# A change to a kernel

A Trainium2 kernel in raw Bass. Each change is traced through the code before it is run; then its result is given, and at the end why.

## The inputs

The reference program's inputs, by name, type and shape:

~~~text
x: float32 [64, 128, 128]
ctx_2048: float32 [64, 77, 256]
mask_S_fk1: float32 [128]
mask_S_fk0: float32 [128]
L0_xattn_wq: float32 [128, 128]
L0_xattn_wk: float32 [256, 32]
L0_xattn_wv: float32 [256, 32]
L0_xattn_wo: float32 [128, 128]
L0_xattn_norm_w: float32 [128]
L1_xattn_Wq: float32 [128, 1024]
L1_xattn_Wk: float32 [256, 1024]
L1_xattn_Wv: float32 [256, 1024]
L1_xattn_Wo: float32 [1024, 128]
L1_xattn_bo: float32 [128]
L1_xattn_token_indices_A: int32 [2]
L1_xattn_token_indices_B: int32 [2]
L2_xattn_wq: float32 [128, 128]
L2_xattn_wk: float32 [256, 32]
L2_xattn_wv: float32 [256, 32]
L2_xattn_wo: float32 [128, 128]
L2_xattn_norm_w: float32 [128]
L3_xattn_Wq: float32 [128, 1024]
L3_xattn_Wk: float32 [256, 1024]
L3_xattn_Wv: float32 [256, 1024]
L3_xattn_Wo: float32 [1024, 128]
L3_xattn_bo: float32 [128]
L3_xattn_token_indices_A: int32 [2]
L3_xattn_token_indices_B: int32 [2]
~~~

## The kernel

This version passes the check below. Parts that the changes do not touch are left out, as marked.

~~~python
from contextlib import ExitStack
import numpy as np
import concourse.bass as bass
from concourse import mybir
ALU = mybir.AluOpType
ACT = mybir.ActivationFunctionType
AX_X = mybir.AxisListType.X
F32 = mybir.dt.float32
F16 = mybir.dt.float16
BF16 = mybir.dt.bfloat16
I32 = mybir.dt.int32
P = 128
H = 16
EPS = 1e-5
SUPPRESS = 20.0
STREAMS = 8
LAYERS = 4
SLOTS = STREAMS * LAYERS
PAIRS = SLOTS // 2
PLACES = [0, 7, 16, 23]
ITEMS = [next((st, la, int(2 * st + PLACES[la] >= SLOTS)) for st in range(STREAMS) for la in range(LAYERS)
              if (2 * st + PLACES[la]) % SLOTS == j) for j in range(SLOTS)]
HI, LO = 0, 1
def build(nc, x_d, ctx_d, mask_a_d, mask_b_d, gqa_w, mha_w, out_d):
    B, T, D = x_d.shape
    S, C = ctx_d.shape[1:]
    KC = C // P
    GD = D // H
    KVG = gqa_w[0]["wk"].shape[1] // GD
    R = H // KVG
    INNER = mha_w[0]["Wq"].shape[1]
    MD = INNER // H
# ... lines 33 to 35 left out
    BANK = 512
# ... lines 37 to 41 left out
    W_V = 64.0
# ... lines 43 to 47 left out
    def stream(j):
        return ITEMS[j % SLOTS][0]
    def layer(j):
        return ITEMS[j % SLOTS][1]
# ... lines 52 to 59 left out
    def exists(it, j):
        return not isinstance(it, int) or 0 <= round_of(it, j) < NIT
    HEADS_G = BANK // (2 * S)
    HALF = H // 2
    G_CHUNKS = [(h, min(a + HALF, h + HEADS_G)) for a in (0, HALF) for h in range(a, a + HALF, HEADS_G)]
    V_CHUNKS = [(n, n + BANK) for n in range(0, INNER, BANK)]
    HEADS_O = 7
    O_PARTS = [(0, 2 * HEADS_O), (2 * HEADS_O, H)]
# ... lines 68 to 79 stand in the diff
        "q_raw": g_each, "q_hi": g_each, "q_mix": g_each,
        "sg_raw": g_each, "ms": g_each, "rstd": g_each, "sg_max": g_each, "sg_sub": times(2, g_each),
# ... lines 82 to 101 stand in the diff
            return sum(per[:j]) - sum(late[:j]) + k if it == 0 else 0
        if isinstance(it, int) and it == NIT:
            return it * sum(per) - sum(late) + sum(late[:j]) + k
        return it * sum(per) - sum(late) + sum(per[:j]) + k
# ... lines 106 to 111 left out
    BLOCK_HEADS = [(c * P // S, min(HS, (c + 1) * P) - 1) for c in range(BLOCKS)]
    BLOCK_HEADS = [(h0, last // S + 1) for h0, last in BLOCK_HEADS]
    PIECE = [sum(h1 - h0 for h0, h1 in BLOCK_HEADS[:c]) for c in range(BLOCKS + 1)]
# ... lines 115 to 120 stand in the diff
        lead = 2 * n + 1 if stream(2 * n + 1) % 2 == 0 else 2 * n + 3
        first = NG // 2 if lead == 2 * n + 1 else 0
        return lead, range(first, first + NG // 2)
    def item_before(it, j):
        return next((i for i in (j - 1, j - 2) if exists(it, i)), None)
# ... lines 126 to 133 stand in the diff
    assert RING_START[PAIRS] % RING == 0
    def ring_bank(n, use):
        return (RING_START[n % PAIRS] + ring_uses(n).index(use)) % RING
    def ring_before(it, n, use):
        order = [u for q in range(n - 3, n + 1) for u in ring_uses(q)]
# ... lines 139 to 145 stand in the diff
    def ring_free(it, n, use):
# ... lines 147 to 149 left out
        kind, j, k = last
        if kind == "ym" and layer(j) == LAYERS - 1:
            return "out", at("out", it, j, 1)
        if kind in ("yg", "ym"):
            name = "xm_f32" if kind == "yg" else "xg_f32"
# ... lines 155 to 161 stand in the diff
            return ctx.enter_context(nc.sbuf_tensor(name, shape, dt))
# ... lines 163 to 165 left out
            return ctx.enter_context(nc.semaphore(name))
# ... lines 167 to 173 stand in the diff
        norm_w = sb("norm_w", [P, 2], F32)
# ... lines 175 to 190 left out
        st_go = in_arena(2 * D, F32).rearrange("p (n d) -> p n d", n=2)
# ... lines 192 to 206 left out
        p_tm = in_arena(2 * H * T, F16).rearrange("p (k a h t) -> p k a h t", k=2, a=2, t=T)
# ... lines 208 to 210 left out
        o_t = in_arena(2 * NOC * T, F16).rearrange("p (a c t) -> p a c t", a=2, t=T)
        ident = sb("ident", [P, P], F32)
        ident_y = sb("ident_y", [P, P], F32)
        log_w = sb("log_w", [P, 1], F32)
        ones = sb("ones", [P, 1], F32)
        minus_half = sb("minus_half", [P, 1], F32)
        part_i = sb("part_i", [P, 1], I32)
        part_f = sb("part_f", [P, 1], F32)
        bits_i = sb("bits_i", [P, 3], I32)
# ... lines 220 to 231 left out
        bias_l = sb("bias_l", [P, P], BF16)
# ... lines 233 to 240 stand in the diff
        x_sq = [sb(f"x_sq{n}", [P, T], F32) for n in range(STREAMS)]
# ... lines 242 to 244 left out
        piece_mask = sb("piece_mask", [P, PIECE[-1]], F16)
# ... lines 246 to 258 stand in the diff
        q_hi = sb("q_hi", [P, R, T], F16)
        q_mix = sb("q_mix", [P, R, T], F16)
# ... lines 261 to 264 left out
        ring = ps("ring", [P, RING, BANK])
# ... lines 266 to 274 left out
        sems = {name: sem(name) for name in PER_ITEM}
# ... lines 276 to 282 left out
        consts_pool = sem("consts_pool")
        pool_step = sem("pool_step")
        dve_step = sem("dve_step")
        ident_ready = sem("ident_ready")
        split_gqa = sem("split_gqa")
        split_vo = sem("split_vo")
        dve_ready = sem("dve_ready")
# ... lines 290 to 293 left out
        NB = len(prep_banks)
# ... lines 295 to 300 left out
        def _(sp):
# ... lines 302 to 345 left out
            def turn_m(it, m, half):
# ... lines 347 to 349 left out
                if exists(it, m - 2):
                    sp.wait_ge(sems["om_raw"], at("om_raw", it, m - 2, 2))
                    sp.nop(nofuse=True)
                    sp.wait_ge(sems[name], at(name, it, m - 2, 16))
# ... lines 354 to 359 stand in the diff
                if exists(it, m - 2):
# ... lines 361 to 368 left out
                sp.wait_ge(sems["x_in"], at("x_in", it, e, 1))
                sp.dma_start(x_nat[st][:, :], x_d[n * STREAMS + st, :, :]).then_inc(load_x[st], 16)
                sp.wait_ge(sems["ct_raw"], at("ct_raw", it, e, 1))
                sp.dma_start(ctx_nat[st][:, :], ctx_d[n * STREAMS + st, :, :]).then_inc(load_c[st], 16)
            def store(it, m):
                sp.wait_ge(sems["out"], at("out", it, m, 1))
# ... lines 375 to 380 stand in the diff
                if layer(g + 4) == 0 and exists(it, g + 4) and exists(it + 1, g + 4):
                    load(it, g + 4)
                if layer(m - 6) == LAYERS - 1 and exists(it, m - 6):
                    store(it, m - 6)
# ... lines 385 to 392 stand in the diff
# ... lines 393 to 401 left out
        def _(pool):
            pool.memset(ident[:, :], 0.0).then_inc(pool_step, 1)
            pool.wait_ge(pool_step, 1)
            pool.affine_select(out=ident[:, :], in_=ident[:, :], compare_op=ALU.not_equal, fill=1.0, base=0,
                               pattern=[[-1, P]], channel_multiplier=1).then_inc(ident_ready, 1)
            pool.memset(ones[:, :], 1.0).then_inc(consts_pool, 1)
            pool.memset(minus_half[:, :], -0.5).then_inc(consts_pool, 1)
            pool.iota(part_i[:, :], pattern=[[0, 1]], base=0, channel_multiplier=1).then_inc(consts_pool, 1)
            pool.iota(key_i[:, :], pattern=[[1, S]], base=0, channel_multiplier=0).then_inc(consts_pool, 1)
            pool.iota(flat_i[:, :], pattern=[[P, BLOCKS]], base=0, channel_multiplier=1).then_inc(consts_pool, 1)
            pool.iota(head_i[:, :], pattern=[[S, H + 1]], base=0, channel_multiplier=0).then_inc(consts_pool, 1)
# ... lines 413 to 417 left out
            pool.memset(zeros[:, :], 0.0).then_inc(consts_pool, 1)
            pool.memset(picks[:, :], 0.0).then_inc(pool_step, 1)
# ... lines 420 to 432 stand in the diff
                             ident[0:S, 0:S].unsqueeze(1).to_broadcast([S, H, S])).then_inc(consts_pool, 1)
            pool.wait_ge(load_small, 16 * SMALL_LOADS)
            def x_parts(it, j):
                st, x = stream(j), "xg_" if is_gqa(j) else "xm_"
# ... lines 437 to 439 left out
                else:
                    n = layer(j) // 2
                    pool.tensor_tensor(x_b[st][:, :], x_f[st][:, :], bo[:, n:n + 1].to_broadcast([P, T]), ALU.add).then_inc(sems["xb"], 1)
# ... lines 443 to 448 stand in the diff
                pool.tensor_tensor(rstd[:, r:r + 1], ms[:, r:r + 1], minus_half[:, :], ALU.pow).then_inc(sems["rstd"], 1)
# ... lines 450 to 461 left out
                pool.wait_ge(sems["kv_lo"], at("kv_lo", it, g, 1))
# ... lines 463 to 467 left out
            def pack_values(it, g):
                pool.wait_ge(sems["vp_copy"], at("vp_copy", it, g, 1))
                if exists(it, g - 4):
                    pool.wait_ge(sems["og_raw"], at("og_raw", it, g - 4, 1))
                pool.tensor_tensor(v_packed[g // 2 % 2][:, :, :, :].rearrange("p n a d -> p n (a d)"), v_all[:, :, :],
                                   piece_mask[:, :].unsqueeze(2).to_broadcast([P, PIECE[-1], 2 * VW]), ALU.mult).then_inc(sems["vp"], 1)
            def low_out(it, m):
                pool.wait_ge(sems["o_hi"], at("o_hi", it, m, 1))
# ... lines 476 to 496 stand in the diff
# ... lines 497 to 507 left out
        def _(act):
            def high(out, in_, scale):
                return act.activation(out, in_, ACT.Copy, scale=scale)
# ... lines 511 to 523 left out
            for n in range(2):
                high(gq_s[:, n, HI], st_gq[:, n, :], W_GQA).then_inc(split_gqa, 1)
                high(gk_s[:, n, HI], st_gk[:, n], W_GQA).then_inc(split_gqa, 1)
                for r in range(R):
                    high(wq_r[n][:, HI, r], st_gq[:, n, :].rearrange("p (g r a d) -> p r g a d", g=KVG, r=R, a=1)[:, r].to_broadcast([P, KVG, 4, GD]), W_GQA).then_inc(split_gqa, 1)
                for kc in range(KC):
# ... lines 530 to 536 stand in the diff
                b = ring_bank(n, ("ct", g, 0))
                act.wait_ge(sems["ct_raw"], at("ct_raw", it, g, 1))
                act.wait_ge(sems["xg_f32"], at("xg_f32", it, g, 1))
                high(ctx_t[stream(g)][:, HI], ring[:, b, CT_IN].rearrange("p (k s) -> p k s", s=S), 1.0).then_inc(sems["ct_hi"], 1)
# ... lines 541 to 544 left out
                    act.wait_ge(sems["kv_lo"], at("kv_lo", it, g - 2, 1))
# ... lines 546 to 554 left out
                    act.wait_ge(sems["vp"], at("vp", it, g - 2, 1))
                high(v_all[:, :, :].rearrange("p n d -> p (n d)"), ring[:, b, 0:PIECE[-1] * 2 * VW], 1.0).then_inc(sems["vp_copy"], 1)
            def folded(it, n, m, k):
                b, (h0, h1) = ring_bank(n, ("g", m, k)), G_CHUNKS[k]
                act.wait_ge(sems["g_raw"], at("g_raw", it, m, k + 1))
                if k == 0 and exists(it, m - 6):
                    act.wait_ge(sems["sm_raw"], at("sm_raw", it, m - 6, 3))
                high(g_s[m // 4 % 2][:, HI, :, h0:h1, :].rearrange("p t h s -> p h t s"),
                     ring[:, b, 0:(h1 - h0) * 2 * S].rearrange("p (h t s) -> p h t s", t=2, s=S), 1.0).then_inc(sems["g_hi"], 1)
# ... lines 564 to 572 stand in the diff
                act.wait_ge(sems["q_raw"], at("q_raw", it, g, 1))
                if exists(it, g - 2):
                    act.wait_ge(sems["q_mix"], at("q_mix", it, g - 2, 1))
                high(q_hi[:, :, :], ring[:, b, :].rearrange("p (r t) -> p r t", t=T), 1.0).then_inc(sems["q_hi"], 1)
# ... lines 577 to 589 left out
            def high_g(it, g, k):
                a, e = G_COLS[k]
                act.wait_ge(sems["pg_exp"], at("pg_exp", it, g, k + 1))
                if exists(it, g - 2):
                    act.wait_ge(sems[f"turned_g{k}"], at(f"turned_g{k}", it, g - 2, 16))
                high(p_sg[k][:, HI, 0:e - a], probs_flat[:, a:e], 1.0).then_inc(sems["pg_hi"], 1)
            def exponential_m(it, m, k):
                hs = slice(k * HALF, (k + 1) * HALF)
                act.wait_ge(sems["sm_sub"], at("sm_sub", it, m, k + 1))
# ... lines 599 to 607 left out
            def high_out(it, m):
                act.wait_ge(sems["om_norm"], at("om_norm", it, m, 2))
# ... lines 610 to 623 stand in the diff
                act.wait_ge(stored[st], 16 * (round_of(it, m) + 1))
                high(y_out[st][:, :], ring[:, b, 0:D], Y_SCALE).then_inc(sems["out"], 1)
            def pair(it, n):
                g, m = 2 * n, 2 * n + 1
                lead, chunks = fold_work(n)
                if exists(it, lead):
                    folded(it, n, lead, chunks[0])
                    folded(it, n, lead, chunks[1])
# ... lines 632 to 641 stand in the diff
                if exists(it, g):
# ... lines 643 to 664 stand in the diff
# ... lines 665 to 673 left out
        def _(dve):
            def low(out, in_, scale, hi):
                return dve.scalar_tensor_tensor(out=out, in0=in_, scalar=scale, in1=hi, op0=ALU.mult, op1=ALU.subtract)
# ... lines 677 to 753 left out
            def split_gqa_weights():
                NSPLIT = 5 + R + KC
                for n in range(2):
# ... lines 757 to 761 left out
                    for kc in range(KC):
# ... lines 763 to 769 stand in the diff
# ... lines 770 to 784 left out
                dve.wait_ge(sems["ct_raw"], at("ct_raw", it, g, 1))
# ... lines 786 to 788 left out
                dve.wait_ge(sems["ct_hi"], at("ct_hi", it, g, 1))
                low(ctx_t[st][:, LO], ring[:, b, CT_IN].rearrange("p (k s) -> p k s", s=S), 1.0, ctx_t[st][:, HI]).then_inc(sems["ct_lo"], 1)
            def keys_values(it, n, g):
                v, b = v_gqa[g // 2 % 2], ring_bank(n, ("kv", g, 0))
                dve.wait_ge(sems["kv_hi"], at("kv_hi", it, g, 1))
                if exists(it, g - 2):
                    dve.wait_ge(sems["kb"], at("kb", it, g - 2, 1))
                mixed(k_mix[:, :], k_hi[:, :], minus_low[:, 0:1], ring[:, b, 0:S])
                low(v[0:S, :, LO, 0:GD], ring[0:S, b, V_COL:V_COL + VGROUPS * GD].rearrange("p (g d) -> p g d", d=GD), 1.0,
                    v[0:S, :, HI, 0:GD]).then_inc(sems["kv_lo"], 1)
            def queries(it, n, g):
                b = ring_bank(n, ("q", g, 0))
                dve.wait_ge(sems["q_hi"], at("q_hi", it, g, 1))
                mixed(q_mix[:, :, :], q_hi[:, :, :], minus_low[:, 1:2], ring[:, b, :].rearrange("p (r t) -> p r t", t=T)).then_inc(sems["q_mix"], 1)
            def folded(it, n, m, k):
                b, (h0, h1) = ring_bank(n, ("g", m, k)), G_CHUNKS[k]
                dve.wait_ge(sems["g_hi"], at("g_hi", it, m, k + 1))
                both = [g_s[m // 4 % 2][:, i, :, h0:h1, :].rearrange("p t h s -> p h t s") for i in (HI, LO)]
                dve.tensor_tensor(both[LO], ring[:, b, 0:(h1 - h0) * 2 * S].rearrange("p (h t s) -> p h t s", t=2, s=S),
# ... lines 808 to 816 stand in the diff
                dve.tensor_scalar(ms[:, r:r + 1], sc_flat[:, SS_COL:SS_COL + 1], SS_MUL, SS_ADD, ALU.mult, ALU.add).then_inc(sems["ms"], 1)
# ... lines 818 to 824 stand in the diff
                                  ALU.subtract).then_inc(done, 1)
            def shifted_free(it, j, k):
                before = item_before(it, j)
# ... lines 828 to 830 left out
            def shift_g(it, g, k):
                dve.wait_ge(sems["sg_max"], at("sg_max", it, g, 1))
# ... lines 833 to 839 stand in the diff
# ... lines 840 to 844 left out
                    dve.wait_ge(sems["ot_raw"], at("ot_raw", it, g - 2, 1))
# ... lines 846 to 848 left out
            def normalise_m(it, n, m, k):
                dve.wait_ge(sems["om_raw"], at("om_raw", it, m, k + 1))
                if k == 1 and exists(it, m - 1):
                    dve.wait_ge(sems["ot_raw"], at("ot_raw", it, m - 1, 1))
# ... lines 853 to 858 left out
# ... lines 859 to 868 stand in the diff
                dve.scalar_tensor_tensor(out=x_f[st][:, :], in0=ring[:, b, 0:T], scalar=Y_SCALE, in1=x_f[st][:, :],
                                         op0=ALU.mult, op1=ALU.add).then_inc(sems["xm_f32"], 1)
            def finish_m(it, n, m):
                st, b = stream(m), ring_bank(n, ("ym", m, 0))
# ... lines 873 to 876 left out
            def pair(it, n):
                g, m = 2 * n, 2 * n + 1
                lead, chunks = fold_work(n)
                if exists(it, g):
# ... lines 881 to 923 stand in the diff
# ... lines 924 to 932 left out
        def _(pe):
            def split_product(out, terms):
                passes = [(a[x], b[y]) for a, b in terms for x, y in ((HI, HI), (HI, LO), (LO, HI))]
                for n, (a, b) in enumerate(passes):
                    ins = pe.matmul(out, a, b, start=(n == 0), stop=(n == len(passes) - 1))
                return ins
            def hl(f):
                return f(HI), f(LO)
            pe.wait_ge(ident_ready, 1)
            for n in range(2):
# ... lines 943 to 954 left out
                for q in range(0, H * KC, 4):
                    if k >= NB:
                        pe.wait_ge(prep_free, k - NB + 1)
                    for m in range(4):
                        place, kc = divmod(q + m, KC)
                        r, pair = place // NOC * MD, place % NOC
                        ins = pe.matmul(prep_banks[k % NB][:, m * P:(m + 1) * P], wk_t[r:r + MD, pair, kc * P:(kc + 1) * P],
# ... lines 962 to 964 left out
# ... lines 965 to 971 stand in the diff
                if free:
                    pe.wait_ge(sems[free[0]], free[1])
                return ring_bank(n, use)
            def turn_inputs(it, n, g):
                st, b = stream(g), bank_for(it, n, ("ct", g, 0))
                pe.wait_ge(load_x[st], 16 * (round_of(it, g) + 1))
                pe.transpose(ring[:, b, X_IN], x_nat[st][:, :], ident[:, :]).then_inc(sems["x_in"], 1)
                pe.wait_ge(load_c[st], 16 * (round_of(it, g) + 1))
                for kc in range(KC):
                    ins = pe.transpose(ring[:, b, P + kc * S:P + (kc + 1) * S], ctx_nat[st][:, kc * P:(kc + 1) * P], ident[0:S, 0:S])
                ins.then_inc(sems["ct_raw"], 1)
# ... lines 983 to 985 left out
                    pe.wait_ge(sems["ct_lo"], at("ct_lo", it, g, 1))
# ... lines 987 to 993 left out
                pe.wait_ge(sems["kv_lo"], at("kv_lo", it, g, 1))
# ... lines 995 to 999 left out
            def queries(it, n, g):
                st, w, b = stream(g), layer(g) // 2, bank_for(it, n, ("q", g, 0))
                pe.wait_ge(sems["xg_lo"], at("xg_lo", it, g, 1))
                for r in range(R):
                    ins = split_product(ring[:, b, r * T:(r + 1) * T],
# ... lines 1005 to 1020 stand in the diff
                    name = "sg_sub" if is_gqa(before) else "sm_sub"
# ... lines 1022 to 1028 left out
                pe.wait_ge(sems["q_mix"], at("q_mix", it, g, 1))
# ... lines 1030 to 1043 left out
                pe.wait_ge(sems["g_lo"], at("g_lo", it, lead, G_NEEDED[k]))
# ... lines 1045 to 1050 left out
                ins.then_inc(sems["sm_raw"], 1)
# ... lines 1052 to 1056 left out
                pe.wait_ge(sems["vp"], at("vp", it, g, 1))
# ... lines 1058 to 1068 left out
            def values_m(it, m):
                if exists(it, m - 1):
# ... lines 1071 to 1098 stand in the diff
                terms = [(hl(lambda i: wo_m[w][:, i, c, :]), hl(lambda i: o_t[:, i, c, :])) for c in range(NOC)]
# ... lines 1100 to 1105 left out
                for i, (o, a) in enumerate(passes):
                    ins = pe.matmul(ring[:, b, 0:D], o, a, start=False, stop=(i == len(passes) - 1))
                ins.then_inc(sems["ym_raw"], 1)
# ... lines 1109 to 1144 stand in the diff
# ... lines 1145 to 1148 left out
            for n in range(PAIRS):
# ... lines 1150 to 1156 stand in the diff
_GQA = ("wq", "wk", "wv", "wo", "norm_w")
# ... lines 1158 to 1178 left out
~~~

## The check

Each version is built for the chip and then run in the instruction-level simulator with its race detector on. The run must end, and the outputs must be finite and agree with the reference within bounds. A version can fail by a data race, a semaphore race, a deadlock, NaN or inf, wrong values, a read of memory that it has not written, or a refusal by the build. The simulator fills memory that was never written with NaN and refuses most reads of bytes that still belong to an earlier tile.

## Change 1, to the kernel above

~~~diff
--- before.py
+++ after.py
@@ -68,12 +68,12 @@
     NG = len(G_CHUNKS)
     assert NG == 6 and len(V_CHUNKS) == 2
     G_NEEDED = [1 + max(n for n, (h0, h1) in enumerate(G_CHUNKS) if h0 * S < min(HS, (k + 1) * BANK)) for k in range(3)]
-    MAX_PARTS = list(zip((0, BANK // S, 2 * BANK // S), (BANK // S, 2 * BANK // S, H)))
+    MAX_PARTS = [(0, 2 * BANK // S), (2 * BANK // S, H)]
     g_each, m_each, g_first, m_last = (1, 0, 1, 0), (0, 1, 0, 1), (1, 0, 0, 0), (0, 0, 0, 1)
     def times(n, per):
         return tuple(n * p for p in per)
     PER_ITEM = {
-        "x_in": g_first, "ct_raw": g_first, "ct_hi": g_first, "ct_lo": g_first,
+        "x_in": g_first, "ct_raw": g_first, "ct_hi": g_first, "ct_lo": g_first, "ct_parts": g_first,
         "kv_raw": g_each, "kv_hi": g_each, "kv_lo": g_each, "kb": g_each,
         "vp_raw": g_each, "vp_copy": g_each, "vp": g_each,
         "xg_f32": g_each, "xg_hi": g_each, "xg_lo": g_each, "sq": g_each,
@@ -82,20 +82,26 @@
         "pg_exp": times(2, g_each), "pg_hi": times(2, g_each), "pg_lo": times(2, g_each),
         "turned_g0": times(16, g_each), "turned_g1": times(16, g_each),
         "og_raw": g_each, "og_rcp": g_each, "og_norm": g_each,
-        "ot_raw": g_each, "ot_hi": g_each, "ot_lo": g_each, "yg_raw": g_each,
+        "ot_raw": g_each, "ot_copy": g_each, "yg_raw": g_each,
         "g_raw": times(NG, m_each), "g_hi": times(NG, m_each), "g_lo": times(NG, m_each),
         "xm_f32": m_each, "xm_hi": m_each, "xm_lo": m_each, "xb": m_each,
-        "sm_raw": times(3, m_each), "sm_max": times(3, m_each), "sm_sub": times(2, m_each),
+        "sm_raw": times(3, m_each), "sm_max": times(2, m_each), "sm_sub": times(2, m_each),
         "pm_exp": times(2, m_each), "pm_hi": times(2, m_each), "pm_lo": times(2, m_each),
         "turned_m0": times(16, m_each), "turned_m1": times(16, m_each),
-        "v_raw": times(2, m_each), "v_hi": times(2, m_each), "v_lo": times(2, m_each),
+        "v_raw": times(2, m_each), "v_hi": times(2, m_each), "v_lo": times(2, m_each), "v_moved": times(16, m_each),
         "om_raw": times(2, m_each), "om_rcp": times(2, m_each), "om_norm": times(2, m_each),
         "o_hi": m_each, "o_lo": m_each, "turned_o": times(16, m_each),
         "ym_raw": m_each, "out": m_last,
     }
     BY_TWO = ("g_raw", "g_hi", "g_lo")
+    THREE_OF_FOUR = ("v_raw", "v_hi", "v_lo", "v_moved")
+    def counts(name, n):
+        st, la, _ = ITEMS[n]
+        if (name in BY_TWO and st % 2) or (name in THREE_OF_FOUR and st % 4 == 3) or (name == "ct_parts" and st % 4 != 3):
+            return 0
+        return PER_ITEM[name][la]
     def at(name, it, j, k):
-        per = [PER_ITEM[name][ITEMS[n][1]] * (name not in BY_TWO or ITEMS[n][0] % 2 == 0) for n in range(SLOTS)]
+        per = [counts(name, n) for n in range(SLOTS)]
         late = [per[n] * ITEMS[n][2] for n in range(SLOTS)]
         it, j = it + j // SLOTS, j % SLOTS
         if isinstance(it, int) and it <= 0:
@@ -115,6 +121,17 @@
     VGROUPS = KVG + max(h1 - h0 for h0, h1 in BLOCK_HEADS) - 1
     VW = GD + 1
     assert CUT % P == 0 and PIECE[-1] * 2 * VW <= BANK
+    PART = -(-S // 3)
+    PART_OF = [(i * PART, min(S, (i + 1) * PART)) for i in range(3)]
+    def part(m):
+        return stream(m) % 4
+    def rows(m):
+        a, e = PART_OF[part(m)]
+        return S + e - a
+    def same_tile_before(m):
+        return m - (8 if part(m) == 1 else 4)
+    def split_stream(m):
+        return m - PLACES[layer(m)] + 2 * (3 - part(m))
     def leader(m):
         return m - 2 * (stream(m) % 2)
     def fold_work(n):
@@ -126,8 +143,8 @@
     def ring_uses(n):
         g, m = 2 * n, 2 * n + 1
         lead, chunks = fold_work(n)
-        return [("g", lead, chunks[0]), ("g", lead, chunks[1]), ("g", lead, chunks[2]), ("ym", m - 6, 0), ("ct", g + 4, 0),
-                ("vp", g, 0), ("yg", g - 4, 0), ("kv", g + 2, 0), ("q", g + 2, 0), ("ot", g - 2, 0),
+        return [("g", lead, chunks[0]), ("g", lead, chunks[1]), ("g", lead, chunks[2]), ("ct", g + 4, 0), ("ym", m - 6, 0),
+                ("yg", g - 4, 0), ("kv", g + 2, 0), ("vp", g, 0), ("q", g + 2, 0), ("ot", g - 2, 0),
                 ("v", m, 0), ("v", m, 1)]
     RING = 3
     RING_START = [sum(len(ring_uses(i)) for i in range(n)) for n in range(PAIRS + 1)]
@@ -139,7 +156,7 @@
         place = len(order) - len(ring_uses(n)) + ring_uses(n).index(use) - RING
         while place >= 0:
             kind, j, k = order[place]
-            if (exists(it, j) and (kind != "ct" or layer(j) == 0)) or (kind == "ot" and exists(it, j + 1)):
+            if (exists(it, j) and (kind != "ct" or layer(j) == 0) and (kind != "v" or part(j) != 3)) or (kind == "ot" and exists(it, j + 1)):
                 return order[place]
             place -= RING
         return None
@@ -155,7 +172,7 @@
             return name, at(name, it, following(j), 1)
         if kind == "ot" and not exists(it, j):
             return "om_norm", at("om_norm", it, j + 1, 2)
-        name = {"g": "g_lo", "kv": "kv_lo", "ct": "ct_lo", "vp": "vp_copy", "q": "q_mix", "v": "v_lo", "ot": "ot_lo"}[kind]
+        name = {"g": "g_lo", "kv": "kv_lo", "ct": "ct_lo", "vp": "vp_copy", "q": "q_mix", "v": "v_lo", "ot": "ot_copy"}[kind]
         return name, at(name, it, j, k + 1)
     with ExitStack() as ctx:
         def sb(name, shape, dt):
@@ -167,7 +184,7 @@
         wq_r = [sb(f"wq_r{n}", [P, 2, R, KVG, 4, GD], F16) for n in range(2)]
         wk_r = [sb(f"wk_r{n}", [P, 2, KC, KVG, 4, GD], F16) for n in range(2)]
         wv_g = [sb(f"wv_g{n}", [P, 2, KC, VGROUPS * GD], F16) for n in range(2)]
-        wo_g = [sb(f"wo_g{n}", [P, 2, D], F16) for n in range(2)]
+        wo_g = [sb(f"wo_g{n}", [P, D], F32) for n in range(2)]
         m_w = [sb(f"m_w{n}", [P, 2, H, KC, D], F16) for n in range(2)]
         wv_m = [sb(f"wv_m{n}", [P, 2, KC, INNER], F16) for n in range(2)]
         wo_m = [sb(f"wo_m{n}", [P, 2, NOC, D], F16) for n in range(2)]
@@ -233,8 +250,8 @@
         bias_r = [sb(f"bias_r{n}", [P, H, S], BF16) for n in range(2)]
         x_nat = [sb(f"x_nat{n}", [P, D], F32) for n in range(STREAMS)]
         ctx_nat = [sb(f"ctx_nat{n}", [S, C], F32) for n in range(STREAMS)]
-        ctx_two = [sb(f"ctx_two{n}", [P, 2, KC, 2, S], F16) for n in range(STREAMS // 2)]
-        ctx_t = [ctx_two[n // 2][:, :, :, n % 2, :] for n in range(STREAMS)]
+        ctx_four = [sb(f"ctx_four{n}", [P, 2, KC, 4, S + PART], F16) for n in range(STREAMS // 4)]
+        ctx_t = [ctx_four[n // 4][:, :, :, n % 4, 0:S] for n in range(STREAMS)]
         x_f = [sb(f"x_f{n}", [P, T], F32) for n in range(STREAMS)]
         x_b = [sb(f"x_b{n}", [P, T], F32) for n in range(STREAMS)]
         x_s = [sb(f"x_s{n}", [P, 2, T], F16) for n in range(STREAMS)]
@@ -246,13 +263,15 @@
         v_all = sb("v_all", [P, PIECE[-1], 2 * VW], F16)
         v_packed = [sb(f"v_packed{n}", [P, PIECE[-1], 2, VW], F16) for n in range(2)]
         zeros = sb("zeros", [P, H * VW], F16)
-        v_mha = [sb(f"v_mha{n}", [P, 2, H, MD + 1], F16) for n in range(2)]
+        v_tile = [sb(f"v_tile{n}", [P, 2, H, MD + 1], F16) for n in range(2)]
+        v_fourth = sb("v_fourth", [P, 2, H, MD + 1], F16)
+        v_mha = [v_tile[0], v_tile[1], v_tile[0], v_fourth]
         p_sm = sb("p_sm", [P, 2, 2, HALF, P], F16)
         p_sg = [sb(f"p_sg{k}", [P, 2, (b1 - b0) * P], F16) for k, (b0, b1) in enumerate(G_BLOCKS)]
         ms = sb("ms", [P, 2], F32)
         rstd = sb("rstd", [P, 2], F32)
         o_ng = sb("o_ng", [P, P], F32)
-        o_tg = sb("o_tg", [P, 2, T], F16)
+        o_tg = sb("o_tg", [P, T], F32)
         k_bd = sb("k_bd", [P, KVG, S], F16)
         k_hi = sb("k_hi", [P, S], F16)
         k_mix = sb("k_mix", [P, S], F16)
@@ -354,6 +373,16 @@
                     sp.nop(nofuse=True)
                 sp.dma_start(p_tm[:, half].rearrange("p a h t -> p (a h) t"),
                              p_sm[:, half].rearrange("p a h s -> p (a h s)"), transpose=True).then_inc(sems[name], 16)
+            def move_values(it, m):
+                a, e = PART_OF[part(m)]
+                sp.wait_ge(sems["v_lo"], at("v_lo", it, m, 2))
+                sp.nop(nofuse=True)
+                fourth = m - 2 * (part(m) + 1)
+                if exists(it, fourth):
+                    sp.wait_ge(sems["om_raw"], at("om_raw", it, fourth, 2))
+                    sp.nop(nofuse=True)
+                sp.dma_start(v_fourth[a:e].rearrange("p a h d -> p (a h d)"),
+                             v_mha[part(m)][S:S + e - a].rearrange("p a h d -> p (a h d)")).then_inc(sems["v_moved"], 16)
             def turn_out(it, m):
                 sp.wait_ge(sems["o_lo"], at("o_lo", it, m, 1))
                 sp.nop(nofuse=True)
@@ -375,6 +404,10 @@
                 sp.dma_start(out_d[round_of(it, m) * STREAMS + stream(m), :, :], y_out[stream(m)][:, :]).then_inc(stored[stream(m)], 16)
             def pair(it, n):
                 g, m = 2 * n, 2 * n + 1
+                if exists(it, m - 2) and part(m - 2) != 3:
+                    move_values(it, m - 2)
+                if exists(it, m - 4):
+                    turn_out(it, m - 4)
                 if exists(it, g):
                     turn_g(it, g, 0)
                     turn_g(it, g, 1)
@@ -385,8 +418,6 @@
                 if exists(it, m):
                     turn_m(it, m, 0)
                     turn_m(it, m, 1)
-                if exists(it, m - 2):
-                    turn_out(it, m - 2)
             for n in range(-3, PAIRS):
                 pair(0, n)
             with sp.Fori(1, NIT - 2) as it:
@@ -420,13 +451,14 @@
             pool.memset(log_w[:, :], float(np.log(W_P))).then_inc(consts_pool, 1)
             for n in range(2):
                 pool.memset(v_gqa[n][:, :, :, :], 0.0).then_inc(pool_step, 1)
-                pool.memset(v_mha[n][:, :, :, :], 0.0).then_inc(pool_step, 1)
+                pool.memset(v_tile[n][:, :, :, :], 0.0).then_inc(pool_step, 1)
+            pool.memset(v_fourth[:, :, :, :], 0.0).then_inc(consts_pool, 1)
             for n in range(STREAMS):
                 pool.memset(y_out[n][:, :], 0.0).then_inc(stored[n], 16)
             pool.wait_ge(pool_step, 6)
             for n in range(2):
                 pool.memset(v_gqa[n][0:S, :, HI, GD:VW], 1.0).then_inc(consts_pool, 1)
-                pool.memset(v_mha[n][0:S, HI, :, MD:MD + 1], 1.0).then_inc(consts_pool, 1)
+                pool.memset(v_tile[n][0:S + PART, HI, :, MD:MD + 1], 1.0).then_inc(consts_pool, 1)
             pool.wait_ge(ident_ready, 1)
             pool.tensor_scalar(ident_y[:, :], ident[:, :], 1.0 / Y_SCALE, None, ALU.mult).then_inc(consts_pool, 1)
             pool.tensor_copy(picks[0:S, 0:HS].rearrange("p (h s) -> p h s", s=S),
@@ -443,6 +475,13 @@
                 pool.tensor_copy(x_s[st][:, HI, :], x_f[st][:, :]).then_inc(sems[x + "hi"], 1)
                 pool.wait_ge(sems[x + "hi"], at(x + "hi", it, j, 1))
                 pool.tensor_tensor(x_s[st][:, LO, :], x_f[st][:, :], x_s[st][:, HI, :], ALU.subtract).then_inc(sems[x + "lo"], 1)
+            def context_parts(it, g):
+                c = ctx_four[stream(g) // 4]
+                pool.wait_ge(sems["ct_lo"], at("ct_lo", it, g, 1))
+                for n, (a, e) in enumerate(PART_OF):
+                    ins = pool.tensor_copy(c[:, :, :, n, S:S + e - a].rearrange("p a k s -> p (a k) s"),
+                                           c[:, :, :, 3, a:e].rearrange("p a k s -> p (a k) s"))
+                ins.then_inc(sems["ct_parts"], 1)
             def inverse_norm(it, g):
                 r = g // 2 % 2
                 pool.wait_ge(sems["ms"], at("ms", it, g, 1))
@@ -476,21 +515,22 @@
                 pool.tensor_tensor(o_s[:, LO, :], o_n, o_s[:, HI, :], ALU.subtract).then_inc(sems["o_lo"], 1)
             def pair(it, n):
                 g, m = 2 * n, 2 * n + 1
-                if exists(it, g):
-                    inverse_norm(it, g)
                 if exists(it, g + 2):
                     x_parts(it, g + 2)
                 if exists(it, g):
+                    inverse_norm(it, g)
                     low_part(it, g, 0)
                     low_part(it, g, 1)
                 if exists(it, g + 2):
                     spread_keys(it, g + 2)
+                if exists(it, g):
+                    pack_values(it, g)
+                if layer(g + 4) == 0 and part(g + 4) == 3 and exists(it, g + 4):
+                    context_parts(it, g + 4)
                 if exists(it, m + 2):
                     x_parts(it, m + 2)
                 if exists(it, m):
                     low_part(it, m, 0)
-                if exists(it, g):
-                    pack_values(it, g)
                 if exists(it, m - 2):
                     low_out(it, m - 2)
                 if exists(it, m):
@@ -530,7 +570,7 @@
                     high(wk_r[n][:, HI, kc], st_gk[:, n, kc, :].rearrange("p (g a d) -> p g a d", g=KVG, a=1).to_broadcast([P, KVG, 4, GD]), W_GQA).then_inc(split_gqa, 1)
                 high(wv_g[n][:, HI, :, 0:KVG * GD], st_gv[:, n, :, :], W_V).then_inc(split_gqa, 1)
                 high(wv_g[n][:, HI, :, KVG * GD:], st_gv[:, n, :, 0:(VGROUPS - KVG) * GD], W_V).then_inc(split_gqa, 1)
-                high(wo_g[n][:, HI], st_go[:, n, :], W_V).then_inc(split_gqa, 1)
+                high(wo_g[n][:, :], st_go[:, n, :], W_V).then_inc(split_gqa, 1)
             split_out(1)
             fold_high(1)
             def turn_context(it, n, g):
@@ -564,9 +604,11 @@
             def values(it, n, m, k):
                 b, (n0, n1) = ring_bank(n, ("v", m, k)), V_CHUNKS[k]
                 act.wait_ge(sems["v_raw"], at("v_raw", it, m, k + 1))
-                if k == 0 and exists(it, m - 4):
-                    act.wait_ge(sems["om_raw"], at("om_raw", it, m - 4, 2))
-                high(v_mha[m // 2 % 2][0:S, HI, n0 // MD:n1 // MD, 0:MD], ring[0:S, b, :].rearrange("p (h d) -> p h d", d=MD),
+                before, r = same_tile_before(m), rows(m)
+                if k == 0 and exists(it, before):
+                    act.wait_ge(sems["om_raw"], at("om_raw", it, before, 2))
+                    act.wait_ge(sems["v_moved"], at("v_moved", it, before, 16))
+                high(v_mha[part(m)][0:r, HI, n0 // MD:n1 // MD, 0:MD], ring[0:r, b, :].rearrange("p (h d) -> p h d", d=MD),
                      1.0).then_inc(sems["v_hi"], 1)
             def queries(it, n, g):
                 b = ring_bank(n, ("q", g, 0))
@@ -610,14 +652,14 @@
                 if exists(it, m - 2):
                     act.wait_ge(sems["turned_o"], at("turned_o", it, m - 2, 16))
                 high(o_s[:, HI, :], o_n, 1.0).then_inc(sems["o_hi"], 1)
-            def high_turned(it, n, g):
+            def turned(it, n, g):
                 b = ring_bank(n, ("ot", g, 0))
                 act.wait_ge(sems["ot_raw"], at("ot_raw", it, g, 1))
                 if exists(it, g + 1):
                     act.wait_ge(sems["om_norm"], at("om_norm", it, g + 1, 2))
                 if exists(it, g - 2):
                     act.wait_ge(sems["yg_raw"], at("yg_raw", it, g - 2, 1))
-                high(o_tg[:, HI, :], ring[:, b, 0:T], 1.0).then_inc(sems["ot_hi"], 1)
+                high(o_tg[:, :], ring[:, b, 0:T], 1.0).then_inc(sems["ot_copy"], 1)
             def last_layer(it, n, m):
                 st, b = stream(m), ring_bank(n, ("ym", m, 0))
                 act.wait_ge(sems["ym_raw"], at("ym_raw", it, m, 1))
@@ -632,10 +674,10 @@
                     folded(it, n, lead, chunks[2])
                 if exists(it, g):
                     exponential_g(it, g, 0)
-                    high_g(it, g, 0)
                 if layer(g + 4) == 0 and exists(it, g + 4):
                     turn_context(it, n, g + 4)
                 if exists(it, g):
+                    high_g(it, g, 0)
                     exponential_g(it, g, 1)
                 if layer(m - 6) == LAYERS - 1 and exists(it, m - 6):
                     last_layer(it, n, m - 6)
@@ -643,22 +685,21 @@
                     high_g(it, g, 1)
                 if exists(it, g + 2):
                     keys_values(it, n, g + 2)
+                    queries(it, n, g + 2)
                 if exists(it, g):
                     picked_values(it, n, g)
                 if exists(it, m):
                     exponential_m(it, m, 0)
-                if exists(it, g + 2):
-                    queries(it, n, g + 2)
-                if exists(it, m):
                     high_m(it, m, 0)
+                if exists(it, m) and part(m) != 3:
+                    values(it, n, m, 0)
                 if exists(it, g - 2):
-                    high_turned(it, n, g - 2)
-                if exists(it, m):
-                    values(it, n, m, 0)
+                    turned(it, n, g - 2)
                 if exists(it, m - 2):
                     high_out(it, m - 2)
+                if exists(it, m) and part(m) != 3:
+                    values(it, n, m, 1)
                 if exists(it, m):
-                    values(it, n, m, 1)
                     exponential_m(it, m, 1)
                     high_m(it, m, 1)
             for n in range(-3, PAIRS):
@@ -763,7 +804,6 @@
                         dve.tensor_copy(wk_r[n][:, LO, kc], gk_s[:, n, LO, kc].rearrange("p (g a d) -> p g a d", g=KVG, a=1).to_broadcast([P, KVG, 4, GD])).then_inc(dve_ready, 1)
                     low(wv_g[n][:, LO, :, 0:KVG * GD], st_gv[:, n, :, :], W_V, wv_g[n][:, HI, :, 0:KVG * GD]).then_inc(dve_ready, 1)
                     low(wv_g[n][:, LO, :, KVG * GD:], st_gv[:, n, :, 0:(VGROUPS - KVG) * GD], W_V, wv_g[n][:, HI, :, KVG * GD:]).then_inc(dve_ready, 1)
-                    low(wo_g[n][:, LO], st_go[:, n, :], W_V, wo_g[n][:, HI]).then_inc(dve_ready, 1)
             turned_weights(0)
             dve.wait_ge(consts_pool, CONSTS)
             dve.wait_ge(load_small, 16 * SMALL_LOADS)
@@ -808,9 +848,9 @@
                                   both[HI], ALU.subtract).then_inc(sems["g_lo"], 1)
             def values(it, n, m, k):
                 b, (n0, n1) = ring_bank(n, ("v", m, k)), V_CHUNKS[k]
-                v, hs = v_mha[m // 2 % 2], slice(n0 // MD, n1 // MD)
+                v, hs, r = v_mha[part(m)], slice(n0 // MD, n1 // MD), rows(m)
                 dve.wait_ge(sems["v_hi"], at("v_hi", it, m, k + 1))
-                low(v[0:S, LO, hs, 0:MD], ring[0:S, b, :].rearrange("p (h d) -> p h d", d=MD), 1.0, v[0:S, HI, hs, 0:MD]).then_inc(sems["v_lo"], 1)
+                low(v[0:r, LO, hs, 0:MD], ring[0:r, b, :].rearrange("p (h d) -> p h d", d=MD), 1.0, v[0:r, HI, hs, 0:MD]).then_inc(sems["v_lo"], 1)
             def maximum_g(it, g):
                 r = g // 2 % 2
                 dve.wait_ge(sems["sg_raw"], at("sg_raw", it, g, 1))
@@ -818,7 +858,7 @@
                 dve.tensor_reduce(row_max[:, :], s_view, AX_X, ALU.max).then_inc(sems["sg_max"], 1)
             def maximum_m(it, m, k):
                 h0, h1 = MAX_PARTS[k]
-                dve.wait_ge(sems["sm_raw"], at("sm_raw", it, m, k + 1))
+                dve.wait_ge(sems["sm_raw"], at("sm_raw", it, m, k + 2))
                 dve.tensor_reduce(row_max[:, h0:h1], s_view[:, h0:h1, :], AX_X, ALU.max).then_inc(sems["sm_max"], 1)
             def shift(hs, done):
                 dve.tensor_tensor(shifted[:, hs, :], s_view[:, hs, :], row_max[:, hs].unsqueeze(2).to_broadcast([P, hs.stop - hs.start, S]),
@@ -833,7 +873,7 @@
                 shifted_free(it, g, k)
                 shift(G_SUB[k], sems["sg_sub"])
             def shift_m(it, m, k):
-                dve.wait_ge(sems["sm_max"], at("sm_max", it, m, k + 2))
+                dve.wait_ge(sems["sm_max"], at("sm_max", it, m, k + 1))
                 shifted_free(it, m, k)
                 shift(slice(k * HALF, (k + 1) * HALF), sems["sm_sub"])
             def normalise_g(it, g):
@@ -859,10 +899,6 @@
                 dve.reciprocal(r, o[:, :, :, MD:MD + 1]).then_inc(sems["om_rcp"], 1)
                 dve.wait_ge(sems["om_rcp"], at("om_rcp", it, m, k + 1))
                 dve.tensor_tensor(dst, o[:, :, :, 0:MD], r.to_broadcast([P, nb, nh, MD]), ALU.mult).then_inc(sems["om_norm"], 1)
-            def low_turned(it, n, g):
-                b = ring_bank(n, ("ot", g, 0))
-                dve.wait_ge(sems["ot_hi"], at("ot_hi", it, g, 1))
-                low(o_tg[:, LO, :], ring[:, b, 0:T], 1.0, o_tg[:, HI, :]).then_inc(sems["ot_lo"], 1)
             def finish_g(it, n, g):
                 st, b = stream(g), ring_bank(n, ("yg", g, 0))
                 dve.wait_ge(sems["yg_raw"], at("yg_raw", it, g, 1))
@@ -881,43 +917,36 @@
                     maximum_g(it, g)
                 if exists(it, lead):
                     folded(it, n, lead, chunks[0])
+                    folded(it, n, lead, chunks[1])
                 if exists(it, g):
                     shift_g(it, g, 0)
-                if exists(it, lead):
-                    folded(it, n, lead, chunks[1])
-                if exists(it, g):
-                    shift_g(it, g, 1)
                 if layer(g + 4) == 0 and exists(it, g + 4):
                     first_x(it, n, g + 4)
                 if exists(it, lead):
                     folded(it, n, lead, chunks[2])
+                if exists(it, g):
+                    shift_g(it, g, 1)
                 if layer(g + 4) == 0 and exists(it, g + 4):
                     turn_context(it, n, g + 4)
+                if exists(it, g - 2):
+                    normalise_g(it, g - 2)
                 if layer(m - 6) != LAYERS - 1 and exists(it, m - 6):
                     finish_m(it, n, m - 6)
-                if exists(it, m):
-                    maximum_m(it, m, 0)
-                if exists(it, g - 2):
-                    normalise_g(it, g - 2)
-                if exists(it, m):
-                    maximum_m(it, m, 1)
                 if exists(it, g - 4):
                     finish_g(it, n, g - 4)
                 if exists(it, m):
+                    maximum_m(it, m, 0)
                     shift_m(it, m, 0)
                 if exists(it, g + 2):
                     keys_values(it, n, g + 2)
+                    queries(it, n, g + 2)
                 if exists(it, m - 2):
                     normalise_m(it, n, m - 2, 0)
                     normalise_m(it, n, m - 2, 1)
-                if exists(it, g + 2):
-                    queries(it, n, g + 2)
                 if exists(it, m):
-                    maximum_m(it, m, 2)
+                    maximum_m(it, m, 1)
                     shift_m(it, m, 1)
-                if exists(it, g - 2):
-                    low_turned(it, n, g - 2)
-                if exists(it, m):
+                if exists(it, m) and part(m) != 3:
                     values(it, n, m, 0)
                     values(it, n, m, 1)
             for n in range(-3, PAIRS):
@@ -965,7 +994,7 @@
             pe.wait_ge(prep_free, 2 * PREP)
             pe.wait_ge(vo_free, 4)
             pe.wait_ge(consts_pool, CONSTS)
-            pe.wait_ge(dve_ready, 1 + 2 * (R + KC + 3))
+            pe.wait_ge(dve_ready, 1 + 2 * (R + KC + 2))
             pe.wait_ge(dve_step, DVE_STEPS)
             def bank_for(it, n, use):
                 free = ring_free(it, n, use)
@@ -1005,16 +1034,20 @@
                                         [(hl(lambda i: wq_r[w][:, i, r].rearrange("p g a d -> p (g a d)")), hl(lambda i: x_s[st][:, i, :]))])
                 ins.then_inc(sems["q_raw"], 1)
             def folded(it, n, m, k):
-                ct, w, b, (h0, h1) = ctx_two[stream(m) // 2], layer(m) // 2, bank_for(it, n, ("g", m, k)), G_CHUNKS[k]
+                two = slice(stream(m) % 4, stream(m) % 4 + 2)
+                ct, w, b, (h0, h1) = ctx_four[stream(m) // 4], layer(m) // 2, bank_for(it, n, ("g", m, k)), G_CHUNKS[k]
                 for h in range(h0, h1):
-                    ins = split_product(ring[:, b, (h - h0) * 2 * S:(h - h0 + 1) * 2 * S],
+                    ins = split_product(ring[:, b, (h - h0) * 2 * S:(h - h0 + 1) * 2 * S].rearrange("p (t s) -> p t s", t=2),
                                         [(hl(lambda i: m_w[w][:, i, m_place(h), kc, :]),
-                                          hl(lambda i: ct[:, i, kc].rearrange("p t s -> p (t s)"))) for kc in range(KC)])
+                                          hl(lambda i: ct[:, i, kc, two, 0:S])) for kc in range(KC)])
                 ins.then_inc(sems["g_raw"], 1)
             def context_values(it, n, m, k):
-                ct, w, b, (n0, n1) = ctx_t[stream(m)], layer(m) // 2, bank_for(it, n, ("v", m, k)), V_CHUNKS[k]
-                split_product(ring[0:S, b, :],
-                              [(hl(lambda i: ct[:, i, kc, :]), hl(lambda i: wv_m[w][:, i, kc, n0:n1])) for kc in range(KC)]).then_inc(sems["v_raw"], 1)
+                w, b, (n0, n1), r = layer(m) // 2, bank_for(it, n, ("v", m, k)), V_CHUNKS[k], rows(m)
+                ct = ctx_four[stream(m) // 4][:, :, :, part(m), :]
+                if k == 0:
+                    pe.wait_ge(sems["ct_parts"], at("ct_parts", it, split_stream(m), 1))
+                split_product(ring[0:r, b, :],
+                              [(hl(lambda i: ct[:, i, kc, 0:r]), hl(lambda i: wv_m[w][:, i, kc, n0:n1])) for kc in range(KC)]).then_inc(sems["v_raw"], 1)
             def scores_free(it, j, halves):
                 before = item_before(it, j)
                 if before is not None:
@@ -1071,28 +1104,31 @@
                     pe.wait_ge(sems["og_norm"], at("og_norm", it, m - 1, 1))
                 if exists(it, m - 2):
                     pe.wait_ge(sems["om_norm"], at("om_norm", it, m - 2, 1))
-                pe.wait_ge(sems["v_lo"], at("v_lo", it, m, 2))
+                if part(m) != 3:
+                    pe.wait_ge(sems["v_lo"], at("v_lo", it, m, 2))
+                else:
+                    pe.wait_ge(sems["v_moved"], at("v_moved", it, m - 2, 16))
                 for k in range(2):
                     pe.wait_ge(sems[f"turned_m{k}"], at(f"turned_m{k}", it, m, 16))
                     for h in range(k * HALF, min((k + 1) * HALF, O_PARTS[0][1])):
                         b, place = divmod(h, HEADS_O)
                         ins = split_product(om_main[:, b, place, :],
-                                            [(hl(lambda i: p_tm[:, k, i, h - k * HALF, :]), hl(lambda i: v_mha[m // 2 % 2][:, i, h, :]))])
+                                            [(hl(lambda i: p_tm[:, k, i, h - k * HALF, :]), hl(lambda i: v_mha[part(m)][:, i, h, :]))])
                 ins.then_inc(sems["om_raw"], 1)
             def rest_and_turn(it, n, g):
                 m, b = g + 1, bank_for(it, n, ("ot", g, 0))
                 if exists(it, m):
                     for h in range(*O_PARTS[1]):
                         ins = split_product(om_rest(b)[:, 0, h - O_PARTS[1][0], :],
-                                            [(hl(lambda i: p_tm[:, 1, i, h - HALF, :]), hl(lambda i: v_mha[m // 2 % 2][:, i, h, :]))])
+                                            [(hl(lambda i: p_tm[:, 1, i, h - HALF, :]), hl(lambda i: v_mha[part(m)][:, i, h, :]))])
                     ins.then_inc(sems["om_raw"], 1)
                 if exists(it, g):
                     pe.wait_ge(sems["og_norm"], at("og_norm", it, g, 1))
                     pe.transpose(ring[:, b, 0:T], o_ng[:, :], ident[:, :]).then_inc(sems["ot_raw"], 1)
             def output_g(it, n, g):
                 w, b = layer(g) // 2, bank_for(it, n, ("yg", g, 0))
-                pe.wait_ge(sems["ot_lo"], at("ot_lo", it, g, 1))
-                split_product(ring[:, b, 0:T], [(hl(lambda i: wo_g[w][:, i, :]), hl(lambda i: o_tg[:, i, :]))]).then_inc(sems["yg_raw"], 1)
+                pe.wait_ge(sems["ot_copy"], at("ot_copy", it, g, 1))
+                pe.matmul(ring[:, b, 0:T], wo_g[w][:, :], o_tg[:, :], start=True, stop=True).then_inc(sems["yg_raw"], 1)
             def output_m(it, n, m):
                 st, w, b = stream(m), layer(m) // 2, bank_for(it, n, ("ym", m, 0))
                 pe.wait_ge(sems["turned_o"], at("turned_o", it, m, 16))
@@ -1109,36 +1145,38 @@
             def pair(it, n):
                 g, m = 2 * n, 2 * n + 1
                 lead, chunks = fold_work(n)
+                if exists(it, lead):
+                    folded(it, n, lead, chunks[0])
                 if exists(it, g):
                     scores_g(it, g)
                 if exists(it, lead):
-                    folded(it, n, lead, chunks[0])
                     folded(it, n, lead, chunks[1])
                     folded(it, n, lead, chunks[2])
+                if exists(it, g - 2):
+                    values_g(it, g - 2)
+                if layer(g + 4) == 0 and exists(it, g + 4):
+                    turn_inputs(it, n, g + 4)
                 if exists(it, m - 6):
                     output_m(it, n, m - 6)
-                if layer(g + 4) == 0 and exists(it, g + 4):
-                    turn_inputs(it, n, g + 4)
                 if exists(it, m):
                     scores_m(it, m, 0)
-                if exists(it, g - 2):
-                    values_g(it, g - 2)
+                if exists(it, g - 4):
+                    output_g(it, n, g - 4)
                 if exists(it, m):
                     scores_m(it, m, 1)
+                if exists(it, g + 2):
+                    keys_values(it, n, g + 2)
                 if exists(it, g):
                     pick_values(it, n, g)
-                if exists(it, g - 4):
-                    output_g(it, n, g - 4)
                 if exists(it, g + 2):
-                    keys_values(it, n, g + 2)
+                    queries(it, n, g + 2)
+                if exists(it, m):
+                    scores_m(it, m, 2)
                 if exists(it, m - 2):
                     values_m(it, m - 2)
-                if exists(it, g + 2):
-                    queries(it, n, g + 2)
                 if exists(it, g - 2) or exists(it, m - 2):
                     rest_and_turn(it, n, g - 2)
-                if exists(it, m):
-                    scores_m(it, m, 2)
+                if exists(it, m) and part(m) != 3:
                     context_values(it, n, m, 0)
                     context_values(it, n, m, 1)
             for n in range(-3, PAIRS):
@@ -1150,7 +1188,7 @@
                 pair(NIT - 1, n)
             for n in range(TAIL):
                 pair(NIT, n)
-CONSTS = 19
+CONSTS = 20
 ARENA = 15180
 SMALL_LOADS = 20
 DVE_STEPS = 73
~~~

### Trace

1. Hunks in order.
- Constants: `MAX_PARTS` goes from three ranges to two. `ct_parts` and `v_moved` are new. `ot_hi`/`ot_lo` become `ot_copy`, and `sm_max` counts 2.
- `counts` zeroes v-semaphores for streams with `st % 4 == 3`, and `ct_parts` for the others.
- Helpers `part`, `rows`, `same_tile_before`, `split_stream`.
- `ring_uses` is reordered; `ring_before` skips "v" of part 3.
- `wo_g` and `o_tg` become F32. `ctx_four` and `v_tile`/`v_fourth` replace `ctx_two`/`v_mha`.
- SP: `move_values` is added, and `turn_out` moves from m-2 to m-4.
- Pool: memsets, `context_parts`, new order in `pair`.
- ACT: `values` over `rows(m)`, `turned`, new order.
- DVE: `low_turned` and the `wo_g` low part go; maxima and order change.
- PE: `context_values` with extra rows, `values_m`, one fp32 output matmul, new order. `CONSTS` is 20.

2. Sizes. `NG == 6` over two halves of 8 heads needs three chunks per half, so `HEADS_G` is 3 (or a nearby cut) and S lies in 65..85. Taking S = 77 as the worked case: PART = 26, parts (0,26), (26,52), (52,77), and `rows` is 103, 103, 102, within 128. The largest S, 85, gives 85 + 29 = 114, still within 128.

3. Maxima. `2 * BANK // S` = 13 heads end at column 1001, inside banks 0 and 1. `maximum_m(0)` waits `sm_raw` k+2 = 2, and part 1 waits 3. `shift_m(0)` reads heads 0..7 after `sm_max` 1; `shift_m(1)` reads 8..15 after 2. The totals per item match `times(2, m_each)`. Closed.

4. Setup counts. Is `pool_step` 6 still right? ident, picks, two `v_gqa` and two `v_tile` memsets make 6, so yes; `v_fourth` adds one to `consts_pool`, 19 to 20. The `dve_ready` target drops by one per weight set, matching the removed `low(wo_g...)`. ACT still increments `split_gqa` 2+R+KC+3 = 5+R+KC times, equal to `NSPLIT`. The DVE wait that carries the `wo_g` write over to PE stands in omitted lines 757 to 761.

5. Ring order. PE issues folds 0,1,2, `turn_inputs`, `output_m`, `output_g`, `keys_values`, `pick_values`, `queries`, `rest_and_turn`, then "v" twice. The new list reads g,g,g,ct,ym,yg,kv,vp,q,ot,v,v: the same order. Three uses back, ct takes the bank of fold 0, kv that of ct, ot that of kv. With part 3 the "v" positions stay but are skipped, and `ring_before` steps back three more. "ot" is freed by `ot_copy`, and `turned` waits `om_norm` of g+1 as well. Closed.

6. Is a cycle made by the new order? DVE `first_x` stands before fold 2, but of the folds PE's `turn_inputs` needs only fold 0's bank (`g_lo`, already done) after PE has issued fold 2. ACT `turn_context` waits for `xg_f32`, which `first_x` produces. ACT's `keys_values` and `queries` precede `exponential_m`; DVE's `shift_m(0)` precedes its own `keys_values`, so neither waits for the other. SP issues `move_values(m-2)` and `turn_out(m-4)` at the top of a pair, from products of earlier pairs; `turn_out` also waits for `ym_raw` of m-6, which PE raises in the same pair without any DMA that SP issues in it. No cycle is seen.

7. Context parts. Stream 3 has g = 6, handled in pair 1 (g+4 = 6). The first reader is m = 7, pair 3, waiting on `split_stream(7)` = 7-7+6 = 6. Stream 4: m = 15 gives 8+6 = 14, copied in pair 5 and read in pair 7. Wrapped m = 1 (stream 5, layer 3, part 1) gives 1-23+4 = -18, that is slot 14 of the round before, the right one. Does the copy overwrite columns that PE still reads? `ct_lo` follows `ct_raw`, an increment on a later PE instruction, and the Trainium skill (TensorE) says matmuls complete in program order. Closed.

8. Operands. `output_g` is an fp32 matmul of SBUF tiles into one bank, with `start=True`: legal. The rearrange `(a k) s` merges strides KC·4·(S+PART) and 4·(S+PART), which are mergeable. The moved rows bring the 1.0 column along, since `v_tile[0:S + PART, HI, :, MD:MD+1]` is set. Extra rows S..S+PART in a part's own matmul need zero padding in `p_tm`; the writer of that padding of `p_sm` is not printed.

9. Tile reuse. Parts 0,1,2,3 use tile 0, tile 1, tile 0, `v_fourth`. For part 2, `same_tile_before` is m-4 (part 0); for part 0, m-4 is part 2; for part 1, m-8 is the last part 1. The buffers are named correctly.

10. Counting `v_moved`. Each group of four adds 16 for parts 0, 1, 2. Take m = 7, 9, 11, 13 in the first round:
- `values(7)` and `values(9)` have no earlier item that exists.
- `values(11)`, pair 5, has before = 7 and waits `at("v_moved", 0, 7, 16)` = 16.
- SP issues `move_values(7)` at the top of pair 4 and `move_values(9)` at the top of pair 5.

Can move 9 be in flight before move 7 has landed? Move 9 waits `sems["v_lo"]` of 9, and `om_raw` of fourth = 9-4 = 5, which does not exist in this round. `v_lo` of 9 follows `v_hi` of 9, whose ACT wait would be for m-8 = 1. None depends on move 7.

11. Other links. Who waits for `v_moved` at all? Only ACT `values`, and PE `values_m` for part 3 (m = 13, in pair 8, wait 48). Neither stands before the issue of move 9. SP's turns in pair 4 wait on probabilities, not on the values. So nothing orders move 7's completion before move 9's increments.

12. Does sharing the SP queue order them? The DMA page of the Trainium skill says completion is not FIFO per issuing engine, and that with two DMAs in flight on one semaphore a lower threshold can be met by increments of the later one. Here the wait for 16 can be met by parts of move 7 and parts of move 9. By that wait alone ACT could then overwrite rows of `v_tile[0]` that move 7 still reads. By contrast `turn_m` waits `sems[name]` at m-2 to 16 before issuing its next DMA on that semaphore; `move_values` has no such line.

13. The other `v_moved` waits. Part 0 (m = 15) waits for m-4 = 11, a total of 48; the next move, of 15, comes only after its own `v_lo`, so 48 is complete. Part 1 (m = 17) waits for 9, a total of 32, which ACT has already passed. PE's 48 is a full total too. Part 2 of the next group (m = 19, waiting 64) repeats the fault beside move 17. So part 2 is the one bad place, in every group.

14. Weighing. Waits, ring, shapes and counts otherwise close; the omitted lines leave the `p_sm` padding and the `split_gqa` wait open. The fault met first is the part 2 wait on `v_moved`, reachable by increments of two unordered DMAs. The forecast is a semaphore race on `v_moved`; a data race on `v_tile[0]` comes second as its consequence.

Verdict before the run: it fails with a semaphore race (chance of passing: 12 in 100).

### Result

The version failed with a semaphore race.

~~~text
SemaphoreRace: Activation (I-4946) waits for semaphore $153 v_moved >= 16, which can be met by SP (I-178) (incremented it to 16) and also by SP (I-213) (incremented it to 32): on hardware the wait may pass after either.
~~~

## Trying a fix

Steps 10 to 12 found it: Activation (I-4946) is the wait for `v_moved` >= 16 in `values(11)`. SP (I-178), move 7, brings the count to 16, and SP (I-213), move 9, to 32, unordered with it. A repair must order each move behind the previous one, as `turn_m` does.

~~~diff
--- before.py
+++ after.py
@@ -378,4 +378,8 @@
                 sp.wait_ge(sems["v_lo"], at("v_lo", it, m, 2))
                 sp.nop(nofuse=True)
+                moved = m - (4 if part(m) == 0 else 2)
+                if exists(it, moved):
+                    sp.wait_ge(sems["v_moved"], at("v_moved", it, moved, 16))
+                    sp.nop(nofuse=True)
                 fourth = m - 2 * (part(m) + 1)
                 if exists(it, fourth):
~~~

Move 9 now waits for the full 16 of move 7, and move 11 for 32; part 0 steps over the part 3 item, so move 15 waits for 48. The wrapped items resolve through `at`. Every later increment thus follows the counted ones. The awaited move is already issued and waits for nothing later, so no cycle appears. No count changes. The left-out writer of the `p_sm` padding and a fault hidden behind this first race remain the risks. Chance of passing: 75 in 100.

The patched version passed the check.

The pass confirms that the waits close the race and make no deadlock in the simulator; on a chip the patched version was not run. It cures the fault, at the price of overlap between moves. "A repair must order each move behind the previous one" is too strong for the reported fault: by the printed lines only part 1's new wait closes it. Part 0's `v_lo` already follows ACT's wait for 48. Move 11 behind move 9 matters only for the wait for 32 in `values(17)`, and ACT has already waited for 48 before that, so on a chip the data would be safe without it; whether the check would accept the kernel without that order was not run. A semaphore per part should also serve, if `values_m` for part 3 then waits for all three; this was not run either. No other printed place needs mending.

## Why change 1 failed

The rule is in the message and on the DMA page of the Trainium skill: completion is not FIFO per issuing engine, and two DMAs in flight on one semaphore can fill each other's count. An increment that a wait did not count but that can help to meet it in a counted one's place races with it when it is ordered neither after the wait nor after the counted increments. The original kernel had neither `v_moved` nor this copy.

The trace in hindsight. Steps 10 to 12 decided it and hold in their conclusion; step 13 rightly finds the same fault at m = 19.

Step 11 is false in "m = 13, in pair 8": `values_m(it, m - 2)` with m - 2 = 13 runs at m = 15, pair 7; the threshold of 48 is right. It is also false in "not on the values": in pair 4 `turn_m` at m = 9 waits for `om_raw` of m = 7, which PE raises after reading `v_tile[0]`. That product waits for `v_lo` of 7 and not for `v_moved`, so the conclusion that nothing orders the two moves stands.

Step 4 left the `split_gqa` wait, and step 8 the `p_sm` padding, to left-out lines. The patched version has the same lines there and passed, so neither fails in the simulator. The data race on `v_tile[0]`, forecast as a consequence, was not reported in either run.

To carry over. When a change puts successive DMAs on one semaphore and a consumer waits for an intermediate total, check that no DMA whose increments that wait does not count can be issued before the counted ones have arrived in full or the wait has passed; a shared issuing queue does not order their completions.
